# Bidirectional selective scan with folded projections, followed by mixture of experts

A Trainium2 kernel in Tile, and a series of changes to it. Each change is traced through the code, then its result is given.

The kernel folds the input projections, then runs eight scan blocks, forward and reverse over two batches, of sixteen channel groups each. In every group ScalarE forms the decays, VectorE multiplies in `inject` and scans four state slices in `hb`, and GpSimd applies the readout (all but one slice of it in the last group), while TensorE sums states and runs products. Beside the scan, one queued step at most begins per group (convolution, `x_proj`, `delta`, gates, later the expert routing), and its activations, Pool work and DMAs drain from `act_q`, `pool_q`, `vec_q` and `sp_q`. Tile derives data dependencies from the order in which the code issues instructions, and `pin` keeps each engine in that order. Gathered tokens then pass through the experts' two layers, and the results go to the output.

## The inputs

The reference program's inputs, by name, type and shape:

~~~text
x: float32 [2, 1024, 256]
cond_8: float32 [2, 8]
L0_cond_W_base: float32 [256, 256]
L0_cond_b_base: float32 [256]
L0_cond_As: float32 [8, 16, 256]
L0_cond_Bs: float32 [8, 256, 16]
L0_attn_in_proj_w: float32 [1024, 256]
L0_attn_out_proj_w: float32 [256, 512]
L0_attn_conv_w_f: float32 [512, 4]
L0_attn_conv_b_f: float32 [512]
L0_attn_x_proj_w_f: float32 [48, 512]
L0_attn_dt_proj_w_f: float32 [512, 16]
L0_attn_dt_proj_b_f: float32 [512]
L0_attn_A_log_f: float32 [512, 16]
L0_attn_D_f: float32 [512]
L0_attn_conv_w_r: float32 [512, 4]
L0_attn_conv_b_r: float32 [512]
L0_attn_x_proj_w_r: float32 [48, 512]
L0_attn_dt_proj_w_r: float32 [512, 16]
L0_attn_dt_proj_b_r: float32 [512]
L0_attn_A_log_r: float32 [512, 16]
L0_attn_D_r: float32 [512]
L0_cond2_weight: float32 [8, 256, 256]
L0_cond2_mask: float32 [256, 256]
L0_cond2_bias: float32 [256]
L0_ffn_Wg: float32 [256, 8]
L0_ffn_bg: float32 [8]
L0_ffn_W1: float32 [8, 256, 1024]
L0_ffn_W2: float32 [8, 1024, 256]
L0_ffn_W3: float32 [8, 256, 1024]
~~~

## The kernel

This version passes the check below. Parts that the changes do not touch are left out, as marked.

~~~python
from contextlib import ExitStack
from functools import partial
import concourse.bass as bass
import concourse.tile as tile
from concourse import mybir
from concourse.bass import ds, ts
from concourse.masks import make_identity, make_upper_triangular
from concourse._compat import with_exitstack
F32 = mybir.dt.float32
BF16 = mybir.dt.bfloat16
I32 = mybir.dt.int32
AF = mybir.ActivationFunctionType
ALU = mybir.AluOpType
AX = mybir.AxisListType
PSUM = bass.MemoryType.PSUM
P = 128
B, L, DM = 2, 1024, 256
NT = B * L
DI, NS, DTR, DC = 512, 16, 16, 4
NE, HF = 8, 1024
TC = 512
KD = DM // P
KI = DI // P
KH = HF // P
NCH = L // TC
PADX = DC - 1
QW = 32
NI = P // QW
NG = NS // NI
NQ = DI // QW
LORA_SCALE = 2.0
NTC = NT // TC
NTT = NT // P
NBLK = 2 * NTT + NE - 1
FIRST = 8
WBUFS = 3
ROW_B, ROW_C, ROW_DT, XROWS = 0, 32, 64, 80
# ... lines 38 to 61 left out
):
    nc = tc.nc
    const = ctx.enter_context(tc.tile_pool(name="const", bufs=1))
    ident = const.tile([P, P], F32, name="ident")
    make_identity(nc, ident)
    xT = const.tile([P, KD, NT], F32, name="xT")
    xT_src = xT_in.rearrange("(k p) t -> p k t", p=P)
    wbotT = const.tile([P, B, KD, DM], F32, name="wbotT")
    c2_bias_sb = const.tile([P, KD], F32, name="c2_bias_sb")
    moe_dram = ctx.enter_context(tc.tile_pool(name="moe_dram", bufs=1, space=bass.MemoryType.DRAM))
    yrows = moe_dram.tile([NT + P, DM], F32, name="yrows")
    xrows = moe_dram.tile([NT + P, DM], F32, name="xrows")
    xrows0 = moe_dram.tile([L, DM], F32, name="xrows0")
    in_eff = const.tile([P, B, KD, 2 * DI], F32, name="in_eff")
    xp = const.tile([P, KI, L + 2 * PADX], F32, name="xp")
    wg_sb = const.tile([P, KD, NE], F32, name="wg_sb")
    bg_sb = const.tile([P, NE], F32, name="bg_sb")
    logits = const.tile([P, NTT, NE], F32, name="logits")
    consumed = const.tile([P, NE], F32, name="consumed")
    eid = const.tile([P, WBUFS + NBLK], F32, name="eid")
    ctl = const.tile([P, 2, NBLK], I32, name="ctl")
    pair = ctx.enter_context(tc.tile_pool(name="pair", bufs=2))
    small = ctx.enter_context(tc.tile_pool(name="small", bufs=2))
    mamba = ExitStack()
    dram = mamba.enter_context(tc.tile_pool(name="dram", bufs=2, space=bass.MemoryType.DRAM))
    mconst = mamba.enter_context(tc.tile_pool(name="mconst", bufs=1))
    in_bias = mconst.tile([P, 2 * KI], F32, name="in_bias")
    dirs = []
    for tag, (conv_w, conv_b, xprojT, dtprojT, dt_b, a_log, d_skip) in (("f", dir_f), ("r", dir_r)):
        dirs.append(
            dict(
                conv_w=mconst.tile([P, KI, DC], F32, name=f"conv_w_{tag}"),
                conv_b=mconst.tile([P, KI], F32, name=f"conv_b_{tag}"),
                xprojT=mconst.tile([P, KI, XROWS], F32, name=f"xprojT_{tag}"),
                dtprojT=mconst.tile([XROWS, DI], F32, name=f"dtprojT_{tag}"),
                dt_b=mconst.tile([P, KI], F32, name=f"dt_b_{tag}"),
                a=mconst.tile([P, NQ, NG], F32, name=f"a_{tag}"),
                d=mconst.tile([P, KI], F32, name=f"d_{tag}"),
                ddiag=mconst.tile([P, KI, P], F32, name=f"ddiag_{tag}"),
            )
        )
    def load_dir(rev):
        conv_w, conv_b, xprojT, dtprojT, dt_b, a_log, d_skip = (dir_f, dir_r)[rev]
        w = dirs[rev]
# ... lines 106 to 114 left out
        nc.scalar.dma_start(w["d"], d_skip)
    def ready_dir(rev):
        w = dirs[rev]
        nc.scalar.activation(w["a"], w["a"], AF.Exp)
        nc.gpsimd.tensor_scalar(w["a"], w["a"], -1.0, None, ALU.mult)
        for d in range(KI):
            nc.gpsimd.tensor_scalar(w["ddiag"][:, d, :], ident, w["d"][:, d : d + 1], None, ALU.mult)
    cdiag = mconst.tile([P, KI, DC, P], F32, name="cdiag")
    def conv_diagonals(rev, d):
        for k in range(DC):
            nc.gpsimd.tensor_scalar(
                cdiag[:, d, k, :], ident, dirs[rev]["conv_w"][:, d, k : k + 1], None, ALU.mult
            )
    with (
        tc.tile_pool(name="fold_sb", bufs=1) as fsb,
        tc.tile_pool(name="c2", bufs=1) as c2,
        tc.tile_pool(name="fold_ps", bufs=2, space=PSUM) as fps,
    ):
        w_baseT_sb = fsb.tile([P, KD, DM], F32, name="w_baseT_sb")
        asT_sb = fsb.tile([P, KD, P], F32, name="asT_sb")
        bsT_sb = fsb.tile([P, DM], F32, name="bsT_sb")
        crow_sb = fsb.tile([P, B], F32, name="crow_sb")
        b_base_sb = fsb.tile([P, KD], F32, name="b_base_sb")
        in_projT_sb = fsb.tile([P, KD, 2 * DI], F32, name="in_projT_sb")
# ... lines 139 to 152 left out
        as_ps = fps.tile([P, DM], F32, tag="w", name="as_ps")
        for k in range(KD):
            nc.tensor.transpose(as_ps[:, ts(k, P)], asT_sb[:, k, :], ident)
        as_sb = fsb.tile([P, DM], F32, name="as_sb")
        nc.vector.tensor_copy(as_sb, as_ps)
        bsT_w = fsb.tile([P, B, DM], F32, name="bsT_w")
        w_eff = fsb.tile([P, B, KD, DM], F32, name="w_eff")
        def effective(b):
# ... lines 161 to 163 left out
            for m in range(KD):
                pw = fps.tile([P, DM], F32, tag="w", name=f"pw_{b}_{m}")
# ... lines 166 to 174 left out
        def effective_in(b, n):
            for k in range(KD):
                pe = fps.tile([P, DI], F32, tag="e", name=f"pe_{b}_{k}_{n}")
                for m in range(KD):
                    nc.tensor.matmul(
                        pe,
                        w_eff[:, b, m, ts(k, P)],
                        in_projT_sb[:, m, ts(n, DI)],
                        start=(m == 0),
                        stop=(m == KD - 1),
                    )
                nc.vector.tensor_copy(in_eff[:, b, k, ts(n, DI)], pe)
        def bias_in(n):
            pib = fps.tile([P, KI], F32, tag="w", name=f"pib_{n}")
            for m in range(KI):
                for k in range(KD):
                    nc.tensor.matmul(
                        pib[:, m : m + 1],
                        in_projT_sb[:, k, ds(n * DI + m * P, P)],
                        b_base_sb[:, k : k + 1],
                        start=(k == 0),
                        stop=(k == KD - 1),
                    )
            nc.vector.tensor_copy(in_bias[:, ts(n, KI)], pib)
# ... lines 199 to 207 left out
        c2_w_sb = c2.tile([P, NE, KD, DM], F32, name="c2_w_sb")
        c2_m_sb = c2.tile([P, KD, DM], F32, name="c2_m_sb")
        y_sb = c2.tile([P, B * NE], F32, name="y_sb")
# ... lines 211 to 228 left out
    out_projT_sb = mconst.tile([P, KI, DM], F32, name="out_projT_sb")
# ... lines 230 to 240 left out
    fold = mconst.tile([P, QW], F32, name="fold")
# ... lines 242 to 245 left out
    hpool = mamba.enter_context(tc.tile_pool(name="hpool", bufs=4, **own))
    ring = mamba.enter_context(tc.tile_pool(name="ring", bufs=3, **own))
    ps_b = mamba.enter_context(tc.tile_pool(name="ps_b", bufs=1, space=PSUM, **own))
    ps_a = mamba.enter_context(tc.tile_pool(name="ps_a", bufs=2, space=PSUM, **own))
    ps_y = mamba.enter_context(tc.tile_pool(name="ps_y", bufs=1, space=PSUM, **own))
    ps_m = mamba.enter_context(tc.tile_pool(name="ps_m", bufs=1, space=PSUM, **own))
    order = []
    for b in range(B):
        order += [(b, 0, c) for c in range(NCH)] + [(b, 1, c) for c in reversed(range(NCH))]
    nblk = len(order)
    total = nblk * NQ
    starting = True
    turn_no = [0]
    def bank(name):
        turn_no[0] += 1
        if starting and turn_no[0] % 3:
            return ps_a.tile([P, TC], F32, tag="da", name=name)
        return ps_m.tile([P, TC], F32, tag="mm", name=name)
    nc.gpsimd.memset(xp[:, :, 0:PADX], 0.0)
    nc.gpsimd.memset(xp[:, :, PADX + L : L + 2 * PADX], 0.0)
    def project(ps, b, m, cols):
        for k in range(KD):
            nc.tensor.matmul(
                ps, in_eff[:, b, k, ts(m, P)], xT[:, k, cols], start=(k == 0), stop=(k == KD - 1)
            )
    def step(product, act=(), hold=1, vector=(), pool=(), then=()):
        return dict(
            product=product,
            act=list(act),
            hold=hold,
            vector=list(vector),
            pool=list(pool),
            then=list(then),
        )
    def step_in(b, c, m):
        box = {}
        def product():
            box["ps"] = bank(f"px_{b}_{c}_{m}")
            project(box["ps"], b, m, ds(b * L + c * TC, TC))
        def evict():
            nc.scalar.activation(
                xp[:, m, ds(PADX + c * TC, TC)],
                box["ps"],
                AF.Identity,
                bias=in_bias[:, m : m + 1],
            )
        return step(product, [evict])
    szs = {}
    def step_gate(i, m):
        b, rev, c = order[i]
        box = {}
        def product():
            if m == 0:
                szs[i] = pair.tile([P, KI, TC], F32, tag="sz", name=f"sz_{i}")
            box["ps"] = bank(f"pz_{i}_{m}")
            project(box["ps"], b, KI + m, ds(b * L + c * TC, TC))
        def evict():
            nc.scalar.activation(
                szs[i][:, m, :], box["ps"], AF.Identity, bias=in_bias[:, KI + m : KI + m + 1]
            )
        return step(product, [evict])
    blocks = {}
    def steps_prepare(i):
        b, rev, c = order[i]
# ... lines 310 to 312 left out
        blk["xc"] = xc = pair.tile([P, KI, TC], F32, tag="xc", name=f"xc_{nm}")
        out = []
        def conv(d):
            box = {}
            def product():
                box["ps"] = bank(f"pcv_{nm}_{d}")
                for k in range(DC):
                    off = c * TC + (2 * PADX - k if rev else k)
                    nc.tensor.matmul(
                        box["ps"],
                        cdiag[:, d, k, :],
                        xp[:, d, ds(off, TC)],
                        start=(k == 0),
                        stop=(k == DC - 1),
                    )
            def evict():
                done = nc.scalar.activation(
                    xc[:, d, :],
                    box["ps"],
                    AF.Silu if starting else AF.Identity,
                    bias=w["conv_b"][:, d : d + 1],
                )
                if starting and d == KI - 1:
                    exp_and_log_after(done)
            return step(product, [evict])
        def exp_and_log_after(done):
            with tc.issue_after(done.ins):
                nc.scalar.preload_act_table_set("natural_log_exp_and_others")
        def silus():
            if rev:
                nc.scalar.activation(szs[i], szs[i], AF.Silu)
            exp_and_log_after(nc.scalar.activation(xc, xc, AF.Silu))
        def x_proj():
            box = {}
            def product():
                box["ps"] = bank(f"pd_{nm}")
                for k in range(KI):
                    nc.tensor.matmul(
                        box["ps"][0:XROWS, :],
                        w["xprojT"][:, k, :],
                        xc[:, k, :],
                        start=(k == 0),
                        stop=(k == KI - 1),
                    )
            def evict():
                blk["xdbl"] = small.tile([XROWS, TC], F32, tag="xdbl", name=f"xdbl_{nm}")
                nc.scalar.copy(blk["xdbl"], box["ps"][0:XROWS, :])
            def write_c():
                blk["crow"] = dram.tile([NI, NG * TC], F32, tag="crow", name=f"crow_{nm}")
                nc.sync.dma_start(
                    blk["crow"].rearrange("i (s t) -> (i s) t", s=NG),
                    blk["xdbl"][ROW_C : ROW_C + NS, :],
                )
            def read_c(s):
                if s == 0:
                    blk["c4"] = pair.tile([P, NG, TC], F32, tag="c4", name=f"c4_{nm}")
                nc.sync.dma_start(
                    blk["c4"][:, s, :],
                    blk["crow"][:, ts(s, TC)].unsqueeze(1).to_broadcast([NI, QW, TC]),
                )
            reads = [partial(read_c, s) for s in range(NG)]
            return step(product, [evict], then=[write_c, None, *reads])
        def delta(d):
            box = {}
            def product():
                box["ps"] = bank(f"pt_{nm}_{d}")
                nc.tensor.matmul(
                    box["ps"],
                    w["dtprojT"][ROW_DT : ROW_DT + DTR, ts(d, P)],
                    blk["xdbl"][ROW_DT : ROW_DT + DTR, :],
                    start=True,
                    stop=True,
                )
                if d == 0:
                    blk["rows"] = dram.tile([2, DI, TC], F32, tag="rows", name=f"rows_{nm}")
            def tile_(tag):
                box[tag] = small.tile([P, TC], F32, tag=tag, name=f"{tag}_{nm}_{d}")
                return box[tag]
            bias = w["dt_b"][:, d : d + 1]
            adder = nc.vector if starting and d < 2 else nc.gpsimd
            def evict1():
                nc.scalar.activation(tile_("dt"), box["ps"], AF.Relu, bias=bias)
            def evict2():
                nc.scalar.activation(tile_("ev"), box["ps"], AF.Abs, bias=bias)
            def act1():
                nc.scalar.activation(box["ev"], box["ev"], AF.Exp, scale=-1.0)
            def act2():
                nc.scalar.activation(tile_("u"), box["ev"], AF.Identity, bias=1.0)
            def act3():
                nc.scalar.activation(tile_("av"), box["u"], AF.Ln)
            def act4():
                nc.scalar.activation(box["u"], box["u"], AF.Identity, bias=-1.0)
            def add1():
                adder.tensor_tensor(box["ev"], box["ev"], box["u"], ALU.subtract)
            def add2():
                adder.tensor_tensor(box["av"], box["av"], box["ev"], ALU.add)
            def add3():
                adder.tensor_tensor(box["dt"], box["dt"], box["av"], ALU.add)
            def add4():
                adder.tensor_tensor(box["u"], box["dt"], xc[:, d, :], ALU.mult)
            def write1():
                nc.sync.dma_start(blk["rows"][0, ts(d, P), :], box["dt"])
            def write2():
                blk["wrote"] = nc.sync.dma_start(blk["rows"][1, ts(d, P), :], box["u"])
                blk["written"] = d + 1
            return step(
                product,
                [evict1, evict2, act1, act2, act3, act4],
                hold=2,
                pool=[add1, add2, add3, add4],
                then=[write1, write2],
            )
        out += [conv(d) for d in range(KI)]
        if i + 1 < nblk and order[i + 1][1] != rev:
            out[-1]["pool"] += [partial(conv_diagonals, 1 - rev, d) for d in range(KI)]
        if not starting:
            out[-1]["act"].append(silus)
            out[-1]["hold"] = 2
        out.append(x_proj())
        out += [delta(d) for d in range(KI)]
        return out
    def step_out(i, m):
        b, rev, c = order[i]
        box = {}
        def product():
            assert (i, KI - 1) in taken
            box["ps"] = bank(f"po_{i}_{m}")
            for k in range(KI):
                nc.tensor.matmul(
                    box["ps"],
                    out_projT_sb[:, k, ts(m, P)],
                    ysums[c][:, k, :],
                    start=(k == 0),
                    stop=(k == KI - 1),
                )
        def evict():
            x_m = xT[:, m, ds(b * L + c * TC, TC)]
            nc.vector.tensor_tensor(x_m, x_m, box["ps"], ALU.add)
        return step(product, hold=0, vector=[evict])
    taken = set()
    states, ysums, hbs, spreads, das, quads = {}, {}, {}, {}, {}, {}
    def broadcast_b(i):
        b4 = blocks[i]["b4"] = ps_b.tile([P, NG, TC], F32, tag="b4", name=f"b4_{i}")
        for s in range(NG):
            nc.tensor.matmul(
                b4[:, s, :],
                sel[:, s].rearrange("n i c -> n (i c)"),
                blocks[i]["xdbl"][ROW_B : ROW_B + NS, :],
                start=True,
                stop=True,
            )
    def spread(j):
        i, g = divmod(j, NQ)
        rows = blocks[i]["rows"]
        assert blocks[i].get("written", 0) > g // NI, (i, g)
        out = []
        for w, tag in enumerate(("dt4", "dtx4")):
            t = ring.tile([P, TC], F32, tag=tag, name=f"{tag}_{j}")
            nc.sync.dma_start(
                t, rows[w, ts(g, QW), :].unsqueeze(0).to_broadcast([NI, QW, TC])
            )
            out.append(t)
        spreads[j] = out
    def decay(j, s):
        if j >= total:
            return
        i, g = divmod(j, NQ)
        da = das[j, s] = ps_a.tile([P, TC], F32, tag="da", name=f"da_{j}_{s}")
        a = dirs[order[i][1]]["a"]
        nc.scalar.activation(da, spreads[j][0], AF.Exp, scale=a[:, g, s : s + 1])
    def inject(j):
        i, g = divmod(j, NQ)
        b, rev, c = order[i]
        if i % NCH == 0 and g == 0:
            states[b, rev] = small.tile([P, NQ, NG], F32, tag="state", name=f"state_{i}")
        hb = hbs[j] = hpool.tile([P, NG, TC], F32, tag="hb", name=f"hb_{j}")
        nc.vector.tensor_tensor(
            hb,
            spreads[j][1].unsqueeze(1).to_broadcast([P, NG, TC]),
            blocks[i]["b4"],
            ALU.mult,
        )
    def scan(j, s):
        i, g = divmod(j, NQ)
        b, rev, c = order[i]
        turned = -1 if rev else 1
        h_s = hbs[j][:, s, ::turned]
        nc.vector.tensor_tensor_scan(
            h_s,
            das.pop((j, s))[:, ::turned],
            h_s,
            0.0 if i % NCH == 0 else states[b, rev][:, g, s : s + 1],
            ALU.mult,
            ALU.add,
        )
    def readout(j):
        i, g = divmod(j, NQ)
        b, rev, c = order[i]
        hb = hbs[j]
        if i % NCH != NCH - 1:
            nc.gpsimd.tensor_copy(states[b, rev][:, g, :], hb[:, :, 0 if rev else TC - 1])
        if j + 1 < total:
            nc.gpsimd.tensor_tensor(hb, hb, blocks[i]["c4"], ALU.mult)
            return
        for s in range(NG):
            eng = nc.vector if s == NG - 1 else nc.gpsimd
            eng.tensor_tensor(hb[:, s, :], hb[:, s, :], blocks[i]["c4"][:, s, :], ALU.mult)
    def add_states(group):
        i, g = divmod(group[0], NQ)
        b, rev, c = order[i]
        d = g // NI
        w, xc = dirs[rev], blocks[i]["xc"]
        if g % NI == 0:
            yp = quads[i] = ps_y.tile([P, TC], F32, tag="yp", name=f"yp_{i}_{d}")
# ... lines 527 to 548 left out
    def take(i, d):
        b, rev, c = order[i]
        if not rev and d == 0:
            ysums[c] = pair.tile([P, KI, TC], F32, tag="ysum", name=f"ysum_{i}")
        yp, ysum = quads[i], ysums[c]
        taken.add((i, d))
        if rev:
            nc.vector.tensor_tensor(ysum[:, d, :], szs[i][:, d, :], yp, ALU.mult)
        else:
            nc.scalar.copy(ysum[:, d, :], yp)
    outs, b_left = {}, []
    def last_out(m, ks):
        if m not in outs:
            if m == 0:
                outs[m] = ps_m.tile([P, TC], F32, tag="mm", name="po_last_0")
            else:
                b_left.append(ps_b.tile([P, NG, TC], F32, tag="b4", name="b_left"))
                outs[m] = b_left[0][:, NG - 1, :]
        for k in ks:
            nc.tensor.matmul(
                outs[m],
                out_projT_sb[:, k, ts(m, P)],
                ysums[order[-1][2]][:, k, :],
                start=(k == 0),
                stop=(k == KI - 1),
            )
    XT = in_eff[:, 0, :, 0:TC]
    xr = in_eff[:, 0, :, TC : 2 * TC].rearrange("p h (q m) -> p h q m", m=DM)
    NQC = TC // P
    NT0 = L // P
    def rows_product(px, t, m):
        for k in range(KD):
            nc.tensor.matmul(
                px,
                wbotT[:, t * TC // L, k, ts(m, P)],
                xT[:, k, ts(t, TC)],
                start=(k == 0),
                stop=(k == KD - 1),
            )
    def rows_evict(px, m):
        nc.scalar.activation(XT[:, m, :], px, AF.Identity, bias=c2_bias_sb[:, m : m + 1])
    def rows_sum(t, m):
        acc = xT[:, m, ts(t, TC)]
        nc.gpsimd.tensor_tensor(acc, acc, XT[:, m, :], ALU.add)
    def logits_product(plog):
        for q in range(NQC):
            for k in range(KD):
                nc.tensor.matmul(
                    plog[:, q, :],
                    XT[:, k, ts(q, P)],
                    wg_sb[:, k, :],
                    start=(k == 0),
                    stop=(k == KD - 1),
                )
    def logits_evict(plog, t):
        nc.vector.tensor_tensor(
            logits[:, ts(t, NQC), :], plog, bg_sb.unsqueeze(1).to_broadcast([P, NQC, NE]), ALU.add
        )
    def turn_rows(pt, h):
        for q in range(2):
            for k in range(KD):
                nc.tensor.transpose(pt[:, q, ts(k, P)], XT[:, k, ts(2 * h + q, P)], ident)
    def turn_evict(pt, h):
        nc.scalar.copy(xr[:, h], pt)
    def write_rows(t, h, eng):
        for dest in (xrows, xrows0)[: 2 if t < NCH else 1]:
            eng.dma_start(
                dest[ds(t * TC + h * 2 * P, 2 * P), :].rearrange("(q p) m -> p q m", p=P), xr[:, h]
            )
    def steps_rows(t):
        def banked(shape, product, evict, nm):
            box = {}
            def start():
                n = 1
                for k in shape[1:]:
                    n *= k
                ps = bank(nm)[:, 0:n]
                if len(shape) == 3:
                    ps = ps.rearrange("p (a b) -> p a b", a=shape[1])
                box["ps"] = ps
                product(ps)
            return start, lambda: evict(box["ps"])
# ... lines 631 to 645 left out
    col = const.tile([P, P], F32, name="col")
    col128 = const.tile([P, NBLK], F32, name="col128")
    rank = const.tile([P, NE], F32, name="rank")
    place = const.tile([P, 3], F32, name="place")
    tilenum = const.tile([P, NTT], F32, name="tilenum")
    ones = const.tile([P, P], BF16, name="ones")
    earlier = const.tile([P, P], BF16, name="earlier")
    def routing_constants():
        def iota(t, pattern, base=0, per_partition=0):
            nc.gpsimd.iota(
                t,
                pattern=pattern,
                base=base,
                channel_multiplier=per_partition,
                allow_small_or_imprecise_dtypes=True,
            )
# ... lines 662 to 673 left out
    def routing(ph, f32, bf16, hoff):
# ... lines 675 to 677 left out
        V = nc.vector
        E = nc.gpsimd if ph == 0 else V
        G = [P, nt, NE]
        def tiles(flat_, **sizes):
            names = " ".join(sizes)
            return flat_.rearrange(f"p ({names}) -> p {names}", **sizes)
# ... lines 684 to 693 left out
        def argmax(i, logit):
            top, hot = tops[:, i], hots[:, i]
            return [
                lambda: V.tensor_reduce(top, logit, AX.X, ALU.max),
                lambda: V.tensor_tensor(
                    hot, logit, top.unsqueeze(2).to_broadcast(G), ALU.is_equal
                ),
                lambda: V.tensor_tensor(hot, hot, rank_b, ALU.mult),
                lambda: V.tensor_reduce(win, hot, AX.X, ALU.max),
                lambda: V.tensor_tensor(hot, rank_b, win.unsqueeze(2).to_broadcast(G), ALU.is_equal),
            ]
# ... lines 705 to 725 left out
        def number(i):
            return lambda: E.tensor_copy(vals[:, 0, ts(i, nt)], tilenum[:, 0:nt])
# ... lines 728 to 753 left out
        def rank_product(ps):
            box["rank"] = ps[:, 0 : npairs + NE]
            pr = ps[:, 0:npairs]
            nc.tensor.matmul(
                pr, ones, cum.rearrange("p e t -> p (e t)"), start=True, stop=False
            )
            nc.tensor.matmul(
                pr, earlier, picked.rearrange("p e t -> p (e t)"), start=False, stop=True
            )
            nc.tensor.matmul(
                ps[:, npairs : npairs + NE], ones, cum[:, :, nt - 1], start=True, stop=True
            )
        r["rank"] = rank_product
        r["rank_out"] = [lambda: nc.scalar.copy(ranked, box["rank"])]
        K = nt
# ... lines 769 to 771 left out
        FB = [P, NE, K]
# ... lines 773 to 793 left out
        ET = [P, NE, nt]
# ... lines 795 to 823 left out
        OK = [P, n2, nb + 1]
# ... lines 825 to 843 left out
        AB = [P, nb, NE]
# ... lines 845 to 860 left out
        PARTS = 4
        HV = [P, n2 // PARTS, 5, nb]
        def values(part):
            return lambda: E.tensor_tensor(
                hv[:, part],
                hot[:, part].unsqueeze(2).to_broadcast(HV),
                vals[:, :, part].rearrange("p c n -> p n c").unsqueeze(3).to_broadcast(HV),
                ALU.mult,
            )
        r["values"] = [values(ts(k, n2 // PARTS)) for k in range(PARTS)]
        def places_hot(i):
# ... lines 872 to 883 left out
            HO = [P, nt, P]
# ... lines 885 to 895 left out
        def slots_product(ps):
            box["slots"] = ps[:, 0 : 5 * nb]
            for n in range(n2):
                nc.tensor.matmul(
                    box["slots"],
                    hoff[n // nt][:, n % nt, :],
                    hv[:, n].rearrange("p c k -> p (c k)"),
                    start=(n == 0),
                    stop=(n == n2 - 1),
                )
        r["slots"] = slots_product
        r["slots_out"] = [lambda: nc.scalar.copy(slots, box["slots"])]
        gate = gates_of[ph] = const.tile([P, nb], F32, name=f"gate_{ph}")
        index = index_of[ph] = const.tile([P, nb], I32, name=f"index_{ph}")
# ... lines 910 to 925 left out
    def slot_of(j):
        ph = int(j >= FIRST)
        return ph, j - ph * FIRST
    def gather(j, xg):
        ph, k = slot_of(j)
        nc.gpsimd.indirect_dma_start(
            out=xg,
            out_offset=None,
            in_=xrows if ph else xrows0,
            in_offset=bass.IndirectOffsetOnAxis(ap=index_of[ph][:, k : k + 1], axis=0),
        )
# ... lines 937 to 961 left out
    def load_weights(j):
        if j < WBUFS:
            wbufs.append(
                (
                    pair.tile([P, KD, HF], F32, tag="sz", name=f"w1_{j}"),
                    pair.tile([P, KD, HF], F32, tag="xc", name=f"w3_{j}"),
                    pair.tile([P, KH, DM], F32, tag="c4", name=f"w2_{j}"),
# ... lines 969 to 978 left out
    with tc.high_priority():
        last = []
        for st in [step_in(0, 0, m) for m in range(KI)] + steps_prepare(0):
# ... lines 982 to 989 left out
            if blocks[0].get("written") == 2 and last:
                with tc.issue_after(blocks[0]["wrote"].ins):
                    for f in last:
                        f()
                last = []
    starting = False
    ready_dir(1)
    def background(i):
        b, rev, c = order[i]
        new = [k for k in range(1, nblk) if order[k][0] != order[k - 1][0]]
        first = [step_in(0, 1, m) for m in range(KI)] if i == 0 else []
        out = [step_out(i - 1, m) for m in range(KD)] if i and order[i - 1][1] else []
        between = []
        if i + 1 in new:
            between += [step_in(b + 1, 1, m) for m in range(KI)]
        if i + 2 in new:
            between += [step_in(b + 1, 0, m) for m in range(KI)]
        if i + 2 < nblk and order[i + 2][1]:
            between += [step_gate(i + 2, m) for m in range(KI)]
        if i + 1 == nblk:
            return t00[2:] + out + [rank_step] + t11 + [None, slot_step]
        *conv, x_proj, d0, d1, d2, d3 = steps_prepare(i + 1)
        assert len(conv) == KI
        deltas = [d0, d1, d2, d3]
        tail = []
        if i + 3 == nblk:
            tail = t01[:2]
        elif i + 2 == nblk:
            between, tail = t01[2:] + t00[:1], t00[1:2]
        rest = [None, x_proj]
        for st in deltas:
            rest += [st, between.pop(0) if between else None]
        return first + conv[:2] + out + conv[2:] + rest + between + tail
    t01, t00, t11 = (steps_rows(t) for t in (1, 0, NCH + 1))
    extra = {}
    def beside(i, g, **what):
        at = extra.setdefault(i * NQ + g, dict(sp=[], act=[], vector=[], pool=[]))
        for k, fs in what.items():
            at[k] += fs
    beside(5, 0, pool=[routing_constants])
    r0 = {}
    def route_first():
        slots = [
            small.tile([P, TC], F32, tag=tag, name=f"route_{tag}") for tag in ("dt", "ev", "u")
        ]
        free = [0] * len(slots)
        def f32(n):
            k = next(k for k in range(len(slots)) if free[k] + n <= TC)
            free[k] += n
            return slots[k][:, free[k] - n : free[k]]
        half = small.tile([P, 2 * TC], BF16, tag="av", name="route_av")
        used = [0]
        def bf16(n):
            used[0] += n
            assert used[0] <= 2 * TC
            return half[:, used[0] - n : used[0]]
        hoff = [
            small.tile([P, NT0, P], BF16, tag=tag, name=f"hoff_0_{tag}") for tag in ("dt", "ev")
        ]
        r0.update(routing(0, f32, bf16, hoff))
        r0["xg"] = small.tile([P, 2, DM], F32, tag="u", name="xg_first")
        halves = small.tile([P, 2, DM], F32, tag="av", name="zeros")
# ... lines 1052 to 1054 left out
    def zero(t0, n):
        nc.sync.dma_start(
            yrows[ds(t0 * P, n * P), :].rearrange("(t p) m -> p t m", p=P),
            r0["zeros"].unsqueeze(1).to_broadcast([P, n, DM]),
        )
    def zero_spare():
        nc.sync.dma_start(xrows[NT : NT + P, :], r0["zeros"])
        zero(NTT, 1)
    def run(*keys):
        def f():
            for k in keys:
                for g in r0[k]:
                    g()
        return [f]
    def run_rank():
        return r0["rank"](bank("prank"))
    def run_slots():
        return r0["slots"](bank("pslot"))
# ... lines 1073 to 1077 left out
    beside(last_block, 5, sp=[zero_spare])
    beside(last_block, 0, act=[route_first])
    beside(last_block, 1, vector=run("first"))
    beside(last_block, 2, vector=run("second"))
    beside(last_block, 3, vector=run("picked", "cum"))
    beside(last_block, 4, act=run("exp"))
    beside(last_block, 5, pool=run("denominator"))
    beside(last_block, 6, vector=run("inverse", "counts", "ends"))
    beside(last_block, 7, vector=run("places"), pool=run("gates"))
    beside(last_block, 8, vector=run("blocks"))
    beside(last_block, 9, vector=run("experts"), pool=run("hot_0"))
    beside(last_block, 10, pool=run("hot_1", "values"))
    beside(last_block, 13, pool=run("index") + [lambda: gather(0, r0["xg"][:, 0, :])])
    beside(last_block, 14, pool=[lambda: gather(1, r0["xg"][:, 1, :])])
    for k in range(4):
        beside(last_block, 11 + k, sp=[partial(load_first, k)])
    beside(last_block, 14, sp=[lambda: load_weights(1)])
    traced = nc.cur_bb.bb.instructions
    pinned = {}
    def pin(start):
        no_sync = mybir.DependencyInfo(
            mybir.DependencyClass.NoSync, mybir.DependencyReason.DATA
        )
        for ins in traced[start:]:
            if ins.engine in pinned:
                tc.add_manual_dep(ins, pinned[ins.engine], no_sync, reason="in order")
            pinned[ins.engine] = ins.name
    AHEAD = 2
    ACT_CAP, POOL_CAP = 4, 2
    steps, held = [], 0
    act_q, pool_q, vec_q, takes, sp_q = [], [], [], {}, {}
    def begin(st):
        nonlocal held
        st["product"]()
        held = st["hold"] + len(st["vector"])
        for k, f in enumerate(st["act"]):
            act_q.append((f, k < st["hold"], st if k == len(st["act"]) - 1 else None))
        vec_q.extend(st["vector"])
    def after_act(j, st):
        if st["pool"]:
            pool_q.extend((f, st if k == len(st["pool"]) - 1 else None) for k, f in enumerate(st["pool"]))
        else:
            after_pool(j, st)
    def after_pool(j, st):
        for k, f in enumerate(st["then"]):
            if f:
                sp_q.setdefault(j + (1 if st["pool"] else 1 + k), []).append(f)
    mark = len(traced)
    broadcast_b(0)
    for j in range(AHEAD):
        spread(j)
# ... lines 1129 to 1131 left out
    for j in range(total):
        mark = len(traced)
        i, g = divmod(j, NQ)
        if g == 0:
            steps += background(i)
        for f in sp_q.pop(j, ()):
            f()
        if j + AHEAD < total:
            spread(j + AHEAD)
        more = extra.pop(j, dict(sp=[], act=[], vector=[], pool=[]))
        for f in more["sp"]:
            f()
        inject(j)
        acts = []
        if ("act", j) in takes:
            acts.append((takes.pop(("act", j)), False, None))
        while act_q and len(acts) < ACT_CAP:
            acts.append(act_q.pop(0))
        for f, frees, st in acts:
            f()
            held -= frees
            if st:
                after_act(j, st)
        for f in more["act"]:
            f()
        if g == NQ - 1 and i + 1 < nblk:
            broadcast_b(i + 1)
        if steps and not held:
            st = steps.pop(0)
            if st:
                begin(st)
        if j and g % 2 == 0:
            add_states((j - 2, j - 1))
            i0, g0 = divmod(j - 2, NQ)
            if g0 % NI == NI - 2:
                rev0 = order[i0][1]
                takes["vec" if rev0 else "act", j + 1 if rev0 else j + 2] = partial(
                    take, i0, g0 // NI
                )
        if j + KD >= total:
            last_out(j + KD - total, range(KI - 1))
        for s in range(NG):
            scan(j, s)
            decay(j + (s + 2) // NG, (s + 2) % NG)
            if s == 1 and ("vec", j) in takes:
                takes.pop(("vec", j))()
            elif s == NG - 2:
                for f in more["vector"]:
                    f()
            elif s == NG - 1 and vec_q:
                vec_q.pop(0)()
                held -= 1
        for f, st in [pool_q.pop(0) for _ in range(min(POOL_CAP, len(pool_q)))]:
            f()
            if st:
                after_pool(j, st)
        for f in more["pool"]:
            f()
        readout(j)
        pin(mark)
    assert not (steps or act_q or pool_q or vec_q or sp_q or extra or takes)
    NH = HF // TC
    def hidden(j, n, xs, pa, pb, h):
        w1_sb, w3_sb, _ = wbufs[j % WBUFS]
        for w_sb, ps in ((w1_sb, pa), (w3_sb, pb)):
            for k in range(KD):
                nc.tensor.matmul(
                    ps, xs[:, k, :], w_sb[:, k, ts(n, TC)], start=(k == 0), stop=(k == KD - 1)
                )
        nc.scalar.activation(h, pa, AF.Silu)
        nc.vector.tensor_tensor(h, h, pb, ALU.mult)
    mark = len(traced)
# ... lines 1204 to 1212 left out
    h_first = small.tile([P, TC], F32, tag="dt", name="h_0_0")
# ... lines 1214 to 1221 left out
    work = ctx.enter_context(tc.tile_pool(name="work", bufs=2, **own))
    gath = ctx.enter_context(tc.tile_pool(name="gath", bufs=6, **own))
    moe = ctx.enter_context(tc.tile_pool(name="moe", bufs=1, **own))
    ps_ab = ctx.enter_context(tc.tile_pool(name="ps_ab", bufs=2, space=PSUM, **own))
    ps_t = ctx.enter_context(tc.tile_pool(name="ps_t", bufs=2, space=PSUM, **own))
    ps_o = ctx.enter_context(tc.tile_pool(name="ps_o", bufs=2, space=PSUM, **own))
    def scale(j):
        ph, k = slot_of(j)
        xg = coming[j]
        nc.vector.tensor_scalar(xg, xg, gates_of[ph][:, k : k + 1], None, ALU.mult)
    def turn(j):
        xg = coming.pop(j)
        pt = ps_t.tile([P, KD, P], F32, tag="t", name=f"pxs_{j}")
        for k in range(KD):
            nc.tensor.transpose(pt[:, k, :], xg[:, ts(k, P)], ident)
        xs = work.tile([P, KD, P], F32, tag="xs", name=f"xs_{j}")
        nc.vector.tensor_copy(xs, pt)
        return xs
    def first_layer(j, n, xs):
        pa = ps_ab.tile([P, TC], F32, tag="pa", name=f"pA_{j}_{n}")
        pb = ps_ab.tile([P, TC], F32, tag="pb", name=f"pB_{j}_{n}")
        h = work.tile([P, TC], F32, tag=f"h{n}", name=f"h_{j}_{n}")
        hidden(j, n, xs, pa, pb, h)
        return h
    def turn_hidden(j, h):
        hT = work.tile([P, KH, P], F32, tag="hT", name=f"hT_{j}")
        per = TC // P
        for n in range(NH):
            pt = ps_t.tile([P, per, P], F32, tag="t", name=f"phT_{j}_{n}")
            for k in range(per):
                nc.tensor.transpose(pt[:, k, :], h[n][:, ts(k, P)], ident)
            copy = nc.scalar.copy if n % 2 == 0 else nc.vector.tensor_copy
            copy(hT[:, ts(n, per), :], pt)
        return hT
    def second_layer(j, hT):
        w2_sb = wbufs[j % WBUFS][2]
        po = ps_o.tile([P, DM], F32, tag="po", name=f"pO_{j}")
        for k in range(KH):
            nc.tensor.matmul(po, hT[:, k, :], w2_sb[:, k, :], start=(k == 0), stop=(k == KH - 1))
        y = work.tile([P, DM], F32, tag="y", name=f"y_{j}")
# ... lines 1262 to 1270 left out
    GATHERS = 3
    coming = {1: r0["xg"][:, 1, :]}
    def fetch(j):
        coming[j] = gath.tile([P, DM], F32, tag="xg", name=f"xg_{j}")
        gather(j, coming[j])
    made = []
    def made_of(dtype, n):
        made.append(moe.tile([P, n], dtype, name=f"route_{len(made)}"))
        return made[-1]
    hoff = [moe.tile([P, NTT, P], BF16, name=f"hoff_1_{i}") for i in range(2)]
    r1 = routing(1, partial(made_of, F32), partial(made_of, BF16), hoff)
    def rank_1():
        r1["rank"](ps_o.tile([P, NE * NTT + NE], F32, tag="po", name="prank_1"))
    def slots_1():
        r1["slots"](ps_o.tile([P, 5 * (NBLK - FIRST)], F32, tag="po", name="pslot_1"))
# ... lines 1286 to 1301 left out
    def route(j):
        if j and slices:
            for f in slices.pop(0):
                f()
# ... lines 1306 to 1309 left out
    for j in range(NBLK):
# ... lines 1311 to 1317 left out
        if not j:
            for m in range(KD):
                px = ps_t.tile([P, TC], F32, tag="t", name=f"pX_{last_t}_{m}")
# ... lines 1321 to 1328 left out
        if not j:
            plog = ps_o.tile([P, NQC, NE], F32, tag="po", name=f"plog_{last_t}")
            logits_product(plog)
            logits_evict(plog, last_t)
            for k in range(2):
                pt = ps_t.tile([P, 2, DM], F32, tag="t", name=f"pxr_{last_t}_{k}")
# ... lines 1335 to 1347 left out
    yrs = [pair.tile([P, L // P, DM], F32, tag="ysum", name=f"yr_{b}") for b in range(B)]
# ... lines 1349 to 1351 left out
    for t in range(NTC):
        yr = yrs[t // NCH][:, ts(t % NCH, NQC), :]
        for m in range(KD):
            pt = ps_ab.tile([P, TC], F32, tag="pa" if m == 0 else "pb", name=f"pyT_{t}_{m}")
# ... lines 1356 to 1360 left out
def kernel(**inputs):
# ... lines 1362 to 1365 left out
    def rows(v):
        return np.reshape(v, (-1, P)).T
# ... lines 1368 to 1401 left out
    for name, v in laid.items():
        v = np.ascontiguousarray(v)
        arrays[f"in_{name}_dram"] = v
        ap[name] = nc.dram_tensor(
            f"in_{name}_dram", v.shape, mybir.dt.from_np(v.dtype), kind="ExternalInput"
        ).ap()
    out = nc.dram_tensor("out_0_dram", (DM, NT), F32, kind="ExternalOutput").ap()
# ... lines 1409 to 1423 left out
~~~

## The check

Each version is built for the chip and then run in the instruction-level simulator with its race detector on. The run must end, and the outputs must be finite and agree with the reference within bounds. A version can fail by a data race (a PSUM bank conflict among them), a semaphore race, a deadlock, NaN or inf, wrong values, a read of memory that it has not written, or a refusal by the build. The simulator fills memory that was never written with NaN and refuses most reads of bytes that still belong to an earlier tile. Tile gives a tile its slot at its first write; tiles of one tag take their slots in the order in which the code first writes them, while other ready work may be reordered; a deadlock over slots is found when the kernel is built.

## Change 1, to the kernel above

~~~diff
--- before.py
+++ after.py
@@ -338,13 +338,25 @@
         def exp_and_log_after(done):
             with tc.issue_after(done.ins):
                 nc.scalar.preload_act_table_set("natural_log_exp_and_others")
-        def silus():
-            if rev:
-                nc.scalar.activation(szs[i], szs[i], AF.Silu)
-            exp_and_log_after(nc.scalar.activation(xc, xc, AF.Silu))
+        def silu(v, tag):
+            box = {}
+            def act1():
+                box["e"] = small.tile([P, TC], F32, tag=tag, name=f"silu_{tag}_{nm}")
+                nc.scalar.activation(box["e"], v, AF.Exp, scale=-1.0)
+            def act2():
+                nc.scalar.activation(box["e"], box["e"], AF.Ln, bias=1.0)
+            def act3():
+                nc.scalar.activation(box["e"], box["e"], AF.Exp, scale=-1.0)
+            def multiply():
+                nc.gpsimd.tensor_tensor(v, v, box["e"], ALU.mult)
+                blk["silus"] = blk.get("silus", 0) + 1
+            return [act1, act2, act3], multiply
+        def also(st, acts, multiply):
+            st.setdefault("also", []).append(step(None, acts, pool=[multiply]))
         def x_proj():
             box = {}
             def product():
+                assert starting or blk["silus"] >= (KI + 2 if rev else KI)
                 box["ps"] = bank(f"pd_{nm}")
                 for k in range(KI):
                     nc.tensor.matmul(
@@ -423,12 +435,21 @@
                 then=[write1, write2],
             )
         out += [conv(d) for d in range(KI)]
+        if not starting:
+            tags = ("ev", "u", "av", "dt")
+            for d, tag in enumerate(tags):
+                acts, multiply = silu(xc[:, d, :], tag)
+                out[d]["act"] += acts
+                out[d]["pool"].append(multiply)
+                if rev and d in (1, 2):
+                    also(out[d], *silu(szs[i][:, d - 1, :], tags[d - 1]))
+            out[-1]["hold"] = len(out[-1]["act"])
         if i + 1 < nblk and order[i + 1][1] != rev:
             out[-1]["pool"] += [partial(conv_diagonals, 1 - rev, d) for d in range(KI)]
-        if not starting:
-            out[-1]["act"].append(silus)
-            out[-1]["hold"] = 2
         out.append(x_proj())
+        if rev:
+            for d in (2, 3):
+                also(out[-1], *silu(szs[i][:, d, :], tags[d]))
         out += [delta(d) for d in range(KI)]
         return out
     def step_out(i, m):
@@ -486,12 +507,17 @@
         if i % NCH == 0 and g == 0:
             states[b, rev] = small.tile([P, NQ, NG], F32, tag="state", name=f"state_{i}")
         hb = hbs[j] = hpool.tile([P, NG, TC], F32, tag="hb", name=f"hb_{j}")
-        nc.vector.tensor_tensor(
-            hb,
-            spreads[j][1].unsqueeze(1).to_broadcast([P, NG, TC]),
-            blocks[i]["b4"],
-            ALU.mult,
-        )
+        parts = [slice(s, s + 1) for s in range(NG)] if g == 0 else [slice(0, NG)]
+        return [
+            partial(
+                nc.vector.tensor_tensor,
+                hb[:, s, :],
+                spreads[j][1].unsqueeze(1).to_broadcast([P, s.stop - s.start, TC]),
+                blocks[i]["b4"][:, s, :],
+                ALU.mult,
+            )
+            for s in parts
+        ]
     def scan(j, s):
         i, g = divmod(j, NQ)
         b, rev, c = order[i]
@@ -1110,8 +1136,10 @@
         nonlocal held
         st["product"]()
         held = st["hold"] + len(st["vector"])
-        for k, f in enumerate(st["act"]):
-            act_q.append((f, k < st["hold"], st if k == len(st["act"]) - 1 else None))
+        for one in [st, *st.get("also", ())]:
+            for k, f in enumerate(one["act"]):
+                frees = one is st and k < st["hold"]
+                act_q.append((f, frees, one if k == len(one["act"]) - 1 else None))
         vec_q.extend(st["vector"])
     def after_act(j, st):
         if st["pool"]:
@@ -1122,6 +1150,13 @@
         for k, f in enumerate(st["then"]):
             if f:
                 sp_q.setdefault(j + (1 if st["pool"] else 1 + k), []).append(f)
+    def next_act(j):
+        nonlocal held
+        f, frees, st = act_q.pop(0)
+        f()
+        held -= frees
+        if st:
+            after_act(j, st)
     mark = len(traced)
     broadcast_b(0)
     for j in range(AHEAD):
@@ -1141,17 +1176,13 @@
         more = extra.pop(j, dict(sp=[], act=[], vector=[], pool=[]))
         for f in more["sp"]:
             f()
-        inject(j)
-        acts = []
+        injects = inject(j)
+        injects.pop(0)()
         if ("act", j) in takes:
-            acts.append((takes.pop(("act", j)), False, None))
-        while act_q and len(acts) < ACT_CAP:
-            acts.append(act_q.pop(0))
-        for f, frees, st in acts:
-            f()
-            held -= frees
-            if st:
-                after_act(j, st)
+            act_q.insert(0, (takes.pop(("act", j)), False, None))
+        for _ in range(min(4 if i!=6 else 6, len(act_q))):
+            next_act(j)
+        late = min(2, len(act_q)) if i!=6 else 0
         for f in more["act"]:
             f()
         if g == NQ - 1 and i + 1 < nblk:
@@ -1172,6 +1203,11 @@
             last_out(j + KD - total, range(KI - 1))
         for s in range(NG):
             scan(j, s)
+            if injects:
+                injects.pop(0)()
+            if s >= NG - 2 and late:
+                next_act(j)
+                late -= 1
             decay(j + (s + 2) // NG, (s + 2) % NG)
             if s == 1 and ("vec", j) in takes:
                 takes.pop(("vec", j))()
~~~

Each one-shot Silu becomes an Exp, Ln, Exp and Pool multiply per slice, x_proj gains an assert on blk["silus"], inject is split at each block's first group, and some queued activations move between scans. Two things are to be checked: whether every multiply that x_proj counts is issued before its product, and whether each small slot's last reader precedes, in the pinned order, the write that reuses it.

Conv 3 has `hold` 4, so `held` clears only after its last activation; that group's Pool phase issues its multiply, and None keeps x_proj behind it. When a reverse block is prepared, d0's tiles replace conv tiles whose multiplies the assert has counted, and d2's replace d0's after `write1` and `write2`. Both places hold.

At most one entry is popped per group, and blocks 4 and 5 list sixteen each. In block 4 a `take` fills one of group 6's four early places, so conv 3's fourth activation runs late, after `if steps and not held`: one gate slides into block 5. There two `szs` activations precede conv 3's four, two run late, and `t01[0]` and `t01[1]` slide into block 6.

The helpers give a token tile five products (two rows, logits, two turns), so block 6 adds fifteen: seventeen for sixteen groups. `t00[1]` begins in the last block's group 0, its logits step in group 1. `logits_evict` runs there at `s == NG - 1`; `run("first")` already reads `logits`, unwritten, at `s == NG - 2`.

Verdict: it reads memory that it has not written, or goes out of bounds.

Result: the version read memory that it had not written, or went out of bounds.

~~~text
RuntimeError: Attempt to read data for sbuf tensor logits_75 (id: 14) accessed memory that's partially uninitialized
~~~

## Change 2, to the kernel above

~~~diff
--- before.py
+++ after.py
@@ -338,10 +338,21 @@
         def exp_and_log_after(done):
             with tc.issue_after(done.ins):
                 nc.scalar.preload_act_table_set("natural_log_exp_and_others")
-        def silus():
-            if rev:
-                nc.scalar.activation(szs[i], szs[i], AF.Silu)
-            exp_and_log_after(nc.scalar.activation(xc, xc, AF.Silu))
+        def silu(v, tag):
+            box = {}
+            def act1():
+                box["e"] = small.tile([P, TC], F32, tag=tag, name=f"silu_{tag}_{nm}")
+                nc.scalar.activation(box["e"], v, AF.Exp, scale=-1.0)
+            def act2():
+                nc.scalar.activation(box["e"], box["e"], AF.Ln, bias=1.0)
+            def act3():
+                nc.scalar.activation(box["e"], box["e"], AF.Exp, scale=-1.0)
+            def multiply():
+                nc.gpsimd.tensor_tensor(v, v, box["e"], ALU.mult)
+                blk["silus"] = blk.get("silus", 0) + 1
+            return [act1, act2, act3], multiply
+        def also(st, acts, multiply):
+            st.setdefault("also", []).append(step(None, acts, pool=[multiply]))
         def x_proj():
             box = {}
             def product():
@@ -423,12 +434,21 @@
                 then=[write1, write2],
             )
         out += [conv(d) for d in range(KI)]
+        if not starting:
+            tags = ("ev", "u", "av", "dt")
+            for d, tag in enumerate(tags):
+                acts, multiply = silu(xc[:, d, :], tag)
+                out[d]["act"] += acts
+                out[d]["pool"].append(multiply)
+                if rev and d in (1, 2):
+                    also(out[d], *silu(szs[i][:, d - 1, :], tags[d - 1]))
+            out[-1]["hold"] = len(out[-1]["act"])
         if i + 1 < nblk and order[i + 1][1] != rev:
             out[-1]["pool"] += [partial(conv_diagonals, 1 - rev, d) for d in range(KI)]
-        if not starting:
-            out[-1]["act"].append(silus)
-            out[-1]["hold"] = 2
         out.append(x_proj())
+        if rev:
+            for d in (2, 3):
+                also(out[-1], *silu(szs[i][:, d, :], tags[d]))
         out += [delta(d) for d in range(KI)]
         return out
     def step_out(i, m):
@@ -1103,15 +1123,17 @@
                 tc.add_manual_dep(ins, pinned[ins.engine], no_sync, reason="in order")
             pinned[ins.engine] = ins.name
     AHEAD = 2
-    ACT_CAP, POOL_CAP = 4, 2
+    ACT_CAP, POOL_CAP = 6, 2
     steps, held = [], 0
     act_q, pool_q, vec_q, takes, sp_q = [], [], [], {}, {}
     def begin(st):
         nonlocal held
         st["product"]()
         held = st["hold"] + len(st["vector"])
-        for k, f in enumerate(st["act"]):
-            act_q.append((f, k < st["hold"], st if k == len(st["act"]) - 1 else None))
+        for one in [st, *st.get("also", ())]:
+            for k, f in enumerate(one["act"]):
+                frees = one is st and k < st["hold"]
+                act_q.append((f, frees, one if k == len(one["act"]) - 1 else None))
         vec_q.extend(st["vector"])
     def after_act(j, st):
         if st["pool"]:
~~~

The whole-tile Silu calls become an Exp, Ln and Exp on ScalarE and a Pool multiply per slice, with temporaries in the small tags, extra work under "also", and ACT_CAP 6. Two things are to be checked: whether all four multiplies on xc are issued before x_proj's product reads it, and whether every reused ev, u, av or dt slot is released without waiting on later pinned work.

Each conv step queues `evict` and three activations, and conv 3's `hold` is 4, so `held` clears only when its last one is issued. Six activations a group finish at most two of these lists, and `POOL_CAP` 2 drains two multiplies a group; the last delta's adds are drained before conv 3 ends. The group that clears `held` pops None, and x_proj's product comes a group later, after all four multiplies on `xc`.

`small` has two slots per tag. A silu tile's last reader is its `multiply`; a delta's are `add2`, `add3`, `write1` and `write2`. A delta's DMAs are issued within four groups of its beginning, and the delta two further on writes its tiles five groups after it. Conv and `szs` tiles are multiplied before the second later tile of their tag, and where one reuses a delta's slot, that delta's DMAs have been issued. Every release therefore precedes the reusing write in pinned order.

The `logits` hook also holds: block 5 loses one group, `t01[1]` and block 6's fifteen entries fill sixteen groups, and the logits step begins in the last block's group 0, ahead of `run("first")` in group 1.

Verdict: it passes the check.

Result: the version passed the check.

## Change 3, on top of change 2

This one passes the check and is taken as given; later changes start from it.

~~~diff
--- before.py
+++ after.py
@@ -506,12 +506,17 @@
         if i % NCH == 0 and g == 0:
             states[b, rev] = small.tile([P, NQ, NG], F32, tag="state", name=f"state_{i}")
         hb = hbs[j] = hpool.tile([P, NG, TC], F32, tag="hb", name=f"hb_{j}")
-        nc.vector.tensor_tensor(
-            hb,
-            spreads[j][1].unsqueeze(1).to_broadcast([P, NG, TC]),
-            blocks[i]["b4"],
-            ALU.mult,
-        )
+        parts = [slice(s, s + 1) for s in range(NG)] if g == 0 else [slice(0, NG)]
+        return [
+            partial(
+                nc.vector.tensor_tensor,
+                hb[:, s, :],
+                spreads[j][1].unsqueeze(1).to_broadcast([P, s.stop - s.start, TC]),
+                blocks[i]["b4"][:, s, :],
+                ALU.mult,
+            )
+            for s in parts
+        ]
     def scan(j, s):
         i, g = divmod(j, NQ)
         b, rev, c = order[i]
@@ -1123,7 +1128,7 @@
                 tc.add_manual_dep(ins, pinned[ins.engine], no_sync, reason="in order")
             pinned[ins.engine] = ins.name
     AHEAD = 2
-    ACT_CAP, POOL_CAP = 6, 2
+    ACT_CAP, POOL_CAP = 4, 2
     steps, held = [], 0
     act_q, pool_q, vec_q, takes, sp_q = [], [], [], {}, {}
     def begin(st):
@@ -1144,6 +1149,13 @@
         for k, f in enumerate(st["then"]):
             if f:
                 sp_q.setdefault(j + (1 if st["pool"] else 1 + k), []).append(f)
+    def next_act(j):
+        nonlocal held
+        f, frees, st = act_q.pop(0)
+        f()
+        held -= frees
+        if st:
+            after_act(j, st)
     mark = len(traced)
     broadcast_b(0)
     for j in range(AHEAD):
@@ -1163,17 +1175,13 @@
         more = extra.pop(j, dict(sp=[], act=[], vector=[], pool=[]))
         for f in more["sp"]:
             f()
-        inject(j)
-        acts = []
+        injects = inject(j)
+        injects.pop(0)()
         if ("act", j) in takes:
-            acts.append((takes.pop(("act", j)), False, None))
-        while act_q and len(acts) < ACT_CAP:
-            acts.append(act_q.pop(0))
-        for f, frees, st in acts:
-            f()
-            held -= frees
-            if st:
-                after_act(j, st)
+            act_q.insert(0, (takes.pop(("act", j)), False, None))
+        for _ in range(min(4 if i<5 else 6, len(act_q))):
+            next_act(j)
+        late = min(2, len(act_q)) if i<5 else 0
         for f in more["act"]:
             f()
         if g == NQ - 1 and i + 1 < nblk:
@@ -1194,6 +1202,11 @@
             last_out(j + KD - total, range(KI - 1))
         for s in range(NG):
             scan(j, s)
+            if injects:
+                injects.pop(0)()
+            if s >= NG - 2 and late:
+                next_act(j)
+                late -= 1
             decay(j + (s + 2) // NG, (s + 2) % NG)
             if s == 1 and ("vec", j) in takes:
                 takes.pop(("vec", j))()
~~~

## Change 4, on top of change 3

~~~diff
--- before.py
+++ after.py
@@ -276,6 +276,7 @@
             vector=list(vector),
             pool=list(pool),
             then=list(then),
+            ready=lambda: True,
         )
     def step_in(b, c, m):
         box = {}
@@ -338,7 +339,7 @@
         def exp_and_log_after(done):
             with tc.issue_after(done.ins):
                 nc.scalar.preload_act_table_set("natural_log_exp_and_others")
-        def silu(v, tag):
+        def silu(v, tag, counts=0):
             box = {}
             def act1():
                 box["e"] = small.tile([P, TC], F32, tag=tag, name=f"silu_{tag}_{nm}")
@@ -349,7 +350,7 @@
                 nc.scalar.activation(box["e"], box["e"], AF.Exp, scale=-1.0)
             def multiply():
                 nc.gpsimd.tensor_tensor(v, v, box["e"], ALU.mult)
-                blk["silus"] = blk.get("silus", 0) + 1
+                blk["gated"] = blk.get("gated", 0) + counts
             return [act1, act2, act3], multiply
         def also(st, acts, multiply):
             st.setdefault("also", []).append(step(None, acts, pool=[multiply]))
@@ -382,7 +383,9 @@
                     blk["crow"][:, ts(s, TC)].unsqueeze(1).to_broadcast([NI, QW, TC]),
                 )
             reads = [partial(read_c, s) for s in range(NG)]
-            return step(product, [evict], then=[write_c, None, *reads])
+            st = step(product, [evict], then=[write_c, None, *reads])
+            st["ready"] = lambda: blk.get("gated") == KI
+            return st
         def delta(d):
             box = {}
             def product():
@@ -437,7 +440,7 @@
         if not starting:
             tags = ("ev", "u", "av", "dt")
             for d, tag in enumerate(tags):
-                acts, multiply = silu(xc[:, d, :], tag)
+                acts, multiply = silu(xc[:, d, :], tag, 1)
                 out[d]["act"] += acts
                 out[d]["pool"].append(multiply)
                 if rev and d in (1, 2):
@@ -1041,7 +1044,7 @@
             tail = t01[:2]
         elif i + 2 == nblk:
             between, tail = t01[2:] + t00[:1], t00[1:2]
-        rest = [None, x_proj]
+        rest = [x_proj]
         for st in deltas:
             rest += [st, between.pop(0) if between else None]
         return first + conv[:2] + out + conv[2:] + rest + between + tail
@@ -1179,14 +1182,14 @@
         injects.pop(0)()
         if ("act", j) in takes:
             act_q.insert(0, (takes.pop(("act", j)), False, None))
-        for _ in range(min(4 if i<5 else 6, len(act_q))):
+        for _ in range(min(ACT_CAP, len(act_q))):
             next_act(j)
-        late = min(2, len(act_q)) if i<5 else 0
+        late = min(2, len(act_q))
         for f in more["act"]:
             f()
         if g == NQ - 1 and i + 1 < nblk:
             broadcast_b(i + 1)
-        if steps and not held:
+        if steps and (not steps[0] or not held and steps[0]["ready"]()):
             st = steps.pop(0)
             if st:
                 begin(st)
~~~

Steps gain a ready test, x_proj waits for blk["gated"] to reach KI in place of a None spacer, None entries pop while held is nonzero, and every block uses one activation pace. Two things are to be checked: whether x_proj becomes ready early enough for the delta writes that spread asserts, and whether slot_step, behind its None, still begins after run("values") has written hv.

Only multiplies on `xc` pass `counts` 1, so `gated` stops at exactly 4, and the last increment happens in conv 3's Pool phase. In block 0, four `step_in` and four conv steps take groups 0 to 7; group 8 runs conv 3's activations and multiply; x_proj begins in group 9 and d0 in 10. Group 11 runs all six of d0's activations, the adds take groups 11 and 12, and `write2` is issued in 13. `spread(16)` asserts in group 14. In block 1, d0 begins in group 9 and also writes in 13; later blocks begin it sooner. Later deltas come every two groups and are needed every four, so the assert holds.

In the last block, `t00[2:]`, `out`, `rank_step` and `t11` are 3 + 2 + 1 + 5 = 11 entries. Each group pops at most one, even a None, so None leaves no earlier than group 11 and slot_step no earlier than 12. `run("values")` is issued in group 10, so `hv` is written first. Block 6's fourteen entries, one waiting group and the carried `t01[1]` fill sixteen groups, so the logits step begins in group 0, before `run("first")`.

Verdict: it passes the check.

Result: the version passed the check.

## Change 5, on top of change 3

~~~diff
--- before.py
+++ after.py
@@ -276,6 +276,7 @@
             vector=list(vector),
             pool=list(pool),
             then=list(then),
+            ready=lambda: True,
         )
     def step_in(b, c, m):
         box = {}
@@ -338,21 +339,10 @@
         def exp_and_log_after(done):
             with tc.issue_after(done.ins):
                 nc.scalar.preload_act_table_set("natural_log_exp_and_others")
-        def silu(v, tag):
-            box = {}
-            def act1():
-                box["e"] = small.tile([P, TC], F32, tag=tag, name=f"silu_{tag}_{nm}")
-                nc.scalar.activation(box["e"], v, AF.Exp, scale=-1.0)
-            def act2():
-                nc.scalar.activation(box["e"], box["e"], AF.Ln, bias=1.0)
-            def act3():
-                nc.scalar.activation(box["e"], box["e"], AF.Exp, scale=-1.0)
-            def multiply():
-                nc.gpsimd.tensor_tensor(v, v, box["e"], ALU.mult)
-                blk["silus"] = blk.get("silus", 0) + 1
-            return [act1, act2, act3], multiply
-        def also(st, acts, multiply):
-            st.setdefault("also", []).append(step(None, acts, pool=[multiply]))
+        def silus():
+            if rev:
+                nc.scalar.activation(szs[i], szs[i], AF.Silu)
+            exp_and_log_after(nc.scalar.activation(xc, xc, AF.Silu))
         def x_proj():
             box = {}
             def product():
@@ -382,7 +372,9 @@
                     blk["crow"][:, ts(s, TC)].unsqueeze(1).to_broadcast([NI, QW, TC]),
                 )
             reads = [partial(read_c, s) for s in range(NG)]
-            return step(product, [evict], then=[write_c, None, *reads])
+            st = step(product, [evict], then=[write_c, None, *reads])
+            st["ready"] = lambda: blk.get("gated") == KI
+            return st
         def delta(d):
             box = {}
             def product():
@@ -434,21 +426,12 @@
                 then=[write1, write2],
             )
         out += [conv(d) for d in range(KI)]
-        if not starting:
-            tags = ("ev", "u", "av", "dt")
-            for d, tag in enumerate(tags):
-                acts, multiply = silu(xc[:, d, :], tag)
-                out[d]["act"] += acts
-                out[d]["pool"].append(multiply)
-                if rev and d in (1, 2):
-                    also(out[d], *silu(szs[i][:, d - 1, :], tags[d - 1]))
-            out[-1]["hold"] = len(out[-1]["act"])
         if i + 1 < nblk and order[i + 1][1] != rev:
             out[-1]["pool"] += [partial(conv_diagonals, 1 - rev, d) for d in range(KI)]
+        if not starting:
+            out[-1]["act"].append(silus)
+            out[-1]["hold"] = 2
         out.append(x_proj())
-        if rev:
-            for d in (2, 3):
-                also(out[-1], *silu(szs[i][:, d, :], tags[d]))
         out += [delta(d) for d in range(KI)]
         return out
     def step_out(i, m):
@@ -1041,7 +1024,7 @@
             tail = t01[:2]
         elif i + 2 == nblk:
             between, tail = t01[2:] + t00[:1], t00[1:2]
-        rest = [None, x_proj]
+        rest = [x_proj]
         for st in deltas:
             rest += [st, between.pop(0) if between else None]
         return first + conv[:2] + out + conv[2:] + rest + between + tail
@@ -1179,9 +1162,9 @@
         injects.pop(0)()
         if ("act", j) in takes:
             act_q.insert(0, (takes.pop(("act", j)), False, None))
-        for _ in range(min(4 if i<5 else 6, len(act_q))):
+        for _ in range(min(ACT_CAP, len(act_q))):
             next_act(j)
-        late = min(2, len(act_q)) if i<5 else 0
+        late = min(2, len(act_q))
         for f in more["act"]:
             f()
         if g == NQ - 1 and i + 1 < nblk:
@@ -1202,11 +1185,6 @@
             last_out(j + KD - total, range(KI - 1))
         for s in range(NG):
             scan(j, s)
-            if injects:
-                injects.pop(0)()
-            if s >= NG - 2 and late:
-                next_act(j)
-                late -= 1
             decay(j + (s + 2) // NG, (s + 2) % NG)
             if s == 1 and ("vec", j) in takes:
                 takes.pop(("vec", j))()
~~~

The whole-tile silus function returns in place of the split one, x_proj gets a ready entry and loses the None before it, and the scan loop no longer calls injects or next_act. Two things are to be checked: whether every slice of hb in a block's first group is written before scan reads it, and whether x_proj's product is issued only after silus has updated xc.

`inject(j)` issues no multiply itself. It returns partials: four of one slice each when `g == 0`, one covering all four slices otherwise. The loop calls `injects.pop(0)()` once, and with the lines after `scan(j, s)` removed nothing calls the remaining three. In group j = 0 only `hb[:, 0:1, :]` is written, and `scan(0, 0)` reads that. `scan(0, 1)` then takes `hbs[j][:, 1, ::turned]` as an input of `tensor_tensor_scan`, with the output in the same place. No instruction has written that slice of `hb`; slices 2 and 3 stand the same.

Conv 3's list is `evict` and `silus` with `hold` 2. Both are issued by `next_act` ahead of the `if steps and not held` test, so x_proj's product follows the update of `xc`. Its `ready` entry compares a `gated` count that no line sets, but no line calls `ready` either. That place holds.

The fault is met in the very first group, at the second scan. On a chip the scan would run on whatever bytes the slot held, so the harm is real.

Verdict: it reads memory that it has not written, or goes out of bounds.

Result: the version read memory that it had not written, or went out of bounds.

~~~text
RuntimeError: Attempt to read data for sbuf tensor hb_0_481 (id: 84) accessed memory that's potentially conflicting with
  - asT_sb_118 (line 134, id: 37)
  - bsT_sb_119 (line 135, id: 38)
~~~
